# Reworked start-up: constants, weights and buffer clears split over three semaphores and overlapped with the first pipeline rounds

A Trainium2 kernel in raw Bass, reviewed for correctness before it was run.

## The reference

~~~python
import numpy as np
import jax
import jax.numpy as jnp
def _softmax(x, axis=-1):
    return jax.nn.softmax(x, axis=axis)
def _gelu(x):
    return jax.nn.gelu(x, approximate=True)
def _silu(x):
    return jax.nn.silu(x)
def _sigmoid(x):
    return jax.nn.sigmoid(x)
def _layernorm(x, axis=-1, eps=1e-05):
    m = jnp.mean(x, axis=axis, keepdims=True)
    v = jnp.var(x, axis=axis, keepdims=True)
    return (x - m) / jnp.sqrt(v + eps)
def _scatter_add(tgt, idx, src, axis=0):
    return tgt.at[idx].add(src)
def _segment_sum(src, seg, n):
    return jax.ops.segment_sum(src, seg, n)
kernel_name = 'mk_macaron_d1_jaxref_r8_3fba7e'
def setup_inputs(seed: int=0):
    np.random.seed(seed)
    _w = jnp.asarray
    def _L0_attn_setup():
        import jax, jax.numpy as jnp
        import numpy as np
        H = 16
        W = 64
        NEG = -1000000000.0
        def _neighborhood(t, nb):
            tp = jnp.pad(t, ((0, 0), (W, W), (0, 0), (0, 0)))
            idx = jnp.arange(nb)[:, None] * W + jnp.arange(3 * W)[None, :]
            return tp[:, idx]
        key = jax.random.key(seed)
        k0, k1, k2 = jax.random.split(key, 3)
        B, N, C = (2, 512, 128)
        x = jax.random.normal(k0, (B, N, C), dtype=jnp.float32)
        w_qkv = jax.random.normal(k1, (C, 3 * C), dtype=jnp.float32) * 0.02
        w_out = jax.random.normal(k2, (C, C), dtype=jnp.float32) * 0.02
        b_out = jnp.zeros((C,), dtype=jnp.float32)
        return {'x': x, 'w_qkv': w_qkv, 'w_out': w_out, 'b_out': b_out}
    _L0_attn_in = _L0_attn_setup()
    def _L0_ffn_setup():
        import jax, jax.numpy as jnp
        import numpy as np
        H = 128
        E = 8
        B, S = (4, 256)
        key = jax.random.key(seed)
        k1, k2, k3, k4 = jax.random.split(key, 4)
        x = jax.random.normal(k1, (B, S, H), dtype=jnp.float32)
        wg = jax.random.normal(k2, (H, E), dtype=jnp.float32) * 0.02
        W = jax.random.normal(k3, (E, H, H), dtype=jnp.float32) * 0.02
        b = jax.random.normal(k4, (E, H), dtype=jnp.float32) * 0.02
        return {'x': x, 'wg': wg, 'W': W, 'b': b}
    _L0_ffn_in = _L0_ffn_setup()
    _d = {'L0_attn_x': _L0_attn_in['x'], 'L0_attn_w_qkv': _L0_attn_in['w_qkv'], 'L0_attn_w_out': _L0_attn_in['w_out'], 'L0_attn_b_out': _L0_attn_in['b_out'], 'L0_ffn_wg': _L0_ffn_in['wg'], 'L0_ffn_W': _L0_ffn_in['W'], 'L0_ffn_b': _L0_ffn_in['b']}
    _x0 = _d['L0_attn_x']
    _d['L0_attn_x'] = jax.random.normal(jax.random.fold_in(jax.random.key(seed), 1), (8, 512, 128), dtype=_x0.dtype)
    del _x0
    return _d
def reference(L0_attn_x, L0_attn_w_qkv, L0_attn_w_out, L0_attn_b_out, L0_ffn_wg, L0_ffn_W, L0_ffn_b):
    def _L0_attn_ref(x, w_qkv, w_out, b_out):
        import jax, jax.numpy as jnp
        import numpy as np
        H = 16
        W = 64
        NEG = -1000000000.0
        def _neighborhood(t, nb):
            tp = jnp.pad(t, ((0, 0), (W, W), (0, 0), (0, 0)))
            idx = jnp.arange(nb)[:, None] * W + jnp.arange(3 * W)[None, :]
            return tp[:, idx]
        B, N, C = x.shape
        Dh = C // H
        scale = Dh ** (-0.5)
        pad = W // 2
        nb = N // W
        qkv = (x @ w_qkv).reshape(B, N, 3, H, Dh)
        q, k, v = (qkv[:, :, 0], qkv[:, :, 1], qkv[:, :, 2])
        qb = q.reshape(B, nb, W, H, Dh)
        kn = _neighborhood(k, nb)
        vn = _neighborhood(v, nb)
        logits = jnp.einsum('bnqhd,bnkhd->bhnqk', qb, kn) * scale
        q_idx = jnp.arange(W)[:, None]
        k_idx = jnp.arange(3 * W)[None, :]
        rel = k_idx - W - q_idx
        win = (rel >= -pad) & (rel <= pad - 1)
        j_abs = jnp.arange(nb)[:, None, None] * W + (k_idx[None] - W)
        valid = win[None] & (j_abs >= 0) & (j_abs < N)
        logits = jnp.where(valid[None, None], logits, NEG)
        attn_local = jax.nn.softmax(logits, axis=-1)
        out_local = jnp.einsum('bhnqk,bnkhd->bnqhd', attn_local, vn).reshape(B, N, H, Dh)
        kg = k[:, ::W]
        vg = v[:, ::W]
        lg = jnp.einsum('bnhd,bghd->bhng', q, kg) * scale
        attn_g = jax.nn.softmax(lg, axis=-1)
        out_global = jnp.einsum('bhng,bghd->bnhd', attn_g, vg)
        out = (out_local + out_global).reshape(B, N, C)
        return out @ w_out + b_out
    def _L0_ffn_ref(x, wg, W, b):
        import jax, jax.numpy as jnp
        import numpy as np
        H = 128
        E = 8
        B, S = (4, 256)
        Bb, Ss, Hh = x.shape
        Ee = wg.shape[1]
        T = Bb * Ss
        C = T // Ee
        xt = x.reshape(T, Hh)
        logits = xt @ wg
        probs = jax.nn.softmax(logits, axis=-1)
        idx = jnp.argmax(probs, axis=-1)
        mask = jax.nn.one_hot(idx, Ee, dtype=xt.dtype)
        locations = jnp.cumsum(mask, axis=0) - mask
        mask = mask * (locations < C).astype(xt.dtype)
        gate = jnp.sum(probs * mask, axis=-1)
        loc_s = jnp.sum(locations * mask, axis=-1).astype(jnp.int32)
        loc_oh = jax.nn.one_hot(loc_s, C, dtype=xt.dtype)
        dispatch = mask[:, :, None] * loc_oh[:, None, :]
        combine = gate[:, None, None] * dispatch
        exp_in = jnp.einsum('tec,th->ech', dispatch, xt)
        exp_out = jnp.einsum('ech,efh->ecf', exp_in, W) + b[:, None, :]
        out = jnp.einsum('tec,ecf->tf', combine, exp_out)
        return out.reshape(Bb, Ss, Hh)
    x = L0_attn_x
    x = x + 0.5 * _L0_ffn_ref(_layernorm(x, axis=-1), L0_ffn_wg, L0_ffn_W, L0_ffn_b)
    x = x + _L0_attn_ref(_layernorm(x, axis=-1), L0_attn_w_qkv, L0_attn_w_out, L0_attn_b_out)
    x = x + 0.5 * _L0_ffn_ref(_layernorm(x, axis=-1), L0_ffn_wg, L0_ffn_W, L0_ffn_b)
    return x
_drawn_inputs = setup_inputs
def setup_inputs(seed=0):
    import zlib
    import numpy as np
    out = dict(_drawn_inputs(seed))
    spreads = {'L0_attn_b_out': (0.0, 0.1)}
    factors = {'L0_attn_w_qkv': 2.951, 'L0_attn_w_out': 2.901, 'L0_ffn_b': 8.0}
    for name, (base, spread) in spreads.items():
        noise = np.random.default_rng([zlib.crc32(name.encode()), seed]).standard_normal(out[name].shape)
        drawn = base * np.exp(spread * noise) if base else spread * noise
        out[name] = jnp.asarray(drawn.astype(out[name].dtype))
    for name, factor in factors.items():
        out[name] = (out[name] * factor).astype(out[name].dtype)
    return out
~~~

## The kernel before

This version passed the check below.

Parts that the change does not touch are left out, as marked.

~~~python
from contextlib import ExitStack
import concourse.bass as bass
from concourse import mybir
F32 = mybir.dt.float32
F16 = mybir.dt.float16
BF16 = mybir.dt.bfloat16
ALU = mybir.AluOpType
ACT = mybir.ActivationFunctionType
AX = mybir.AxisListType
P = 128
NB = 8
SEQ = 512
TILES = SEQ // P
E = 8
CAP = NB * SEQ // E
H = 16
DH = P // H
W = 64
BLOCKS = SEQ // W
HALO = W // 2
KEYS = SEQ + 2 * HALO
G = SEQ // W
C4 = H // 4
ROUTES = TILES * 2 * E
TERMS = 3
STACK = 4 * DH * TERMS
SCALE = float(DH) ** -0.5
EPS = 1e-5
NEG = -1.0e9
VW = DH + 1
IDENT = 0
TRI = IDENT + P
ONES = TRI + P
MASKS = ONES + P
HEADS = MASKS + 3 * W
FIRST = HEADS + H
NCONST = FIRST + E
USES = {
# ... lines 39 to 45 left out
def build(nc, x, w_q, w_k, w_v, w_out, b_out, w_gate, w_exp, b_exp, const, out):
    x_v = x.rearrange("b (t p) c -> b p t c", p=P)
    out_v = out.rearrange("b (t p) c -> b p t c", p=P)
    with ExitStack() as ctx:
        def sb(name, shape, dt=F32):
            return ctx.enter_context(nc.sbuf_tensor(name, shape, dt))
        def sem(name):
            return ctx.enter_context(nc.semaphore(name))
        q_dram = nc.dram_tensor("q_parts", (P, TERMS, SEQ), F16).ap()
        k_dram = nc.dram_tensor("k_parts", (P, TERMS, KEYS), F16).ap()
        m_dram = nc.dram_tensor("max_parts", (H, 2, 8, 32), F16).ap()
        wq_s, wk_s, wv_s, wo_s = (sb(n, [P, P]) for n in ("wq_s", "wk_s", "wv_s", "wo_s"))
        bout_s = sb("bout_s", [P, P])
        wg_s = sb("wg_s", [P, E])
        we_s = sb("we_s", [P, E * P])
        bexp_s = sb("bexp_s", [ROUTES, 2, TILES, P])
        cst = sb("cst", [P, NCONST])
        ident = cst[:, IDENT:IDENT + P]
        heads = cst[:, HEADS:HEADS + H]
        first = cst[:, FIRST:FIRST + E]
        identb = sb("identb", [P, P], BF16)
        trib = sb("trib", [P, P], BF16)
# ... lines 68 to 96 left out
        odd = [sb(f"odd{f}", [P, TILES, P]) for f in range(2)]
        nt = sb("nt", [P, KEYS])
        qf = sb("qf", [P, SEQ])
        kf = sb("kf", [P, SEQ])
        q3 = sb("q3", [P, TERMS, SEQ], F16)
        k3 = sb("k3", [P, TERMS, KEYS], F16)
        kge = sb("kge", [P, H, G])
        xgr = sb("xgr", [P, H, G])
# ... lines 105 to 111 left out
        nmax = sb("nmax", [P, 2, 32], F16)
        qx = [sb(f"qx{i}", [P, C4, 4, SEQ], F16) for i in range(2)]
        ks = [sb(f"ks{i}", [P, C4, KEYS], F16) for i in range(2)]
        va = [sb(f"va{i}", [P, BLOCKS, H, VW]) for i in range(2)]
        pgt = [sb(f"pgt{i}", [P, SEQ]) for i in range(2)]
        vge = [sb(f"vge{i}", [P, H, DH]) for i in range(2)]
        x1b = [sb(f"x1b{i}", [P, TILES, P]) for i in range(2)]
        pr = [sb(f"pr{i}", [P, H, W]) for i in range(2)]
        osb = [sb(f"osb{i}", [P, SEQ]) for i in range(2)]
        rl = [sb(f"rl{i}", [P, H]) for i in range(2)]
        ol = [sb(f"ol{i}", [P, H, DH]) for i in range(2)]
        og = [sb(f"og{i}", [P, P]) for i in range(2)]
        bt = [sb(f"bt{i}", [P, P]) for i in range(2)]
        bank = {n: ctx.enter_context(nc.psum_tensor(f"bank_{n}", [P, 512], F32)) for n in ("T", "Y0", "Y1", "O")}
        for n in ("S0", "S1"):
            bank[n] = ctx.enter_context(nc.psum_tensor(f"bank_{n}", [P, 1024], F32))
        T, Y0, Y1, O = bank["T"], bank["Y0"], bank["Y1"], bank["O"]
        full = {n: sem(f"bank_full_{n}") for n in bank if n != "O"}
        read = {n: sem(f"bank_read_{n}") for n in bank}
        s_bank = {u: n for n in ("S0", "S1") for u in USES[n]}
        per, sems = {}, {}
        def signal(name, count):
            per[name] = count
            sems[name] = sem(name)
        consts_loaded, consts_ready, zeros_ready = (sem(n) for n in ("consts_loaded", "consts_ready", "zeros_ready"))
        signal("lexp_ready", 1)
        signal("hot_ready", 1)
        signal("gm_ready", 1)
        for f in range(3):
            signal(f"var_ready{f}", 1)
            signal(f"rstd_ready{f}", 1)
            signal(f"shift_ready{f}", 1)
            signal(f"xn_ready{f}", TILES)
        signal("x_loaded", 16)
        signal("x1_ready", TILES)
        signal("x1b_ready", 1)
        signal("q_hi_ready", 1)
        signal("k_hi_ready", 1)
        signal("q_lo_ready", 1)
        signal("k_lo_ready", 1)
        signal("q_in_dram", 16)
        signal("k_in_dram", 16)
        signal("k_stacked", 16)
        signal("q_spread", 4 * 16)
        for half in range(2):
            signal(f"max_in_dram{half}", 16)
# ... lines 158 to 166 left out
        signal("stored", 16)
        steps = {s: sem(f"dve_steps_{s}") for s in "pgabcde"}
        LAG = {"p": -1, "g": 0, "a": 0, "b": 1, "c": 2, "d": 2, "e": 3}
        class Round:
            def __init__(self, stages, i, parity):
                if "a" in stages or "e" in stages:
                    stages += "g"
                self.stages, self.i, self.parity = stages, i, parity
                self.steps = dict.fromkeys("pgabcde", 0)
                self.claims = dict.fromkeys(USES, 0)
                self.order = {n: [u for u in USES[n] if u[0] in stages] for n in USES}
            def seq(self, stage):
                return self.i - LAG[stage]
# ... lines 180 to 183 left out
            def uses_before(self, n):
                before = 0
                for s in "gabcde":
                    count = sum(u[0] == s for u in USES[n])
                    before = before + count * (self.seq(s) if s in self.stages else min(max(self.seq(s), 0), NB))
                return before
            def nth(self, name, k, stage):
                return self.seq(stage) * per[name] + k
            def ran(self, stage, back=1):
                return type(self.i) is not int or self.seq(stage) >= back
            def last(self, name, stage, back=1):
                return (self.seq(stage) - back + 1) * per[name]
            def filled(self, n, use):
                return self.position(n, use) + 1
            def emptied(self, n, use):
                return self.position(n, use) + 2
            def ffns(self):
                return slice(0 if "a" in self.stages else 1, 2 if "e" in self.stages else 1)
            def both(self):
                return "a" in self.stages and "e" in self.stages
            def claim(self, n, use):
                assert self.order[n][self.claims[n]] == use, (n, use, self.order[n][self.claims[n]])
                self.claims[n] += 1
                return self.position(n, use) + 1
            def step(self, stage, k):
                return self.seq(stage) * DVE_STEPS[stage] + k
            def mark(self, stage):
                self.steps[stage] += 1
                return self.steps[stage]
        def rounds(eng, body):
            body(Round("p", -1, 1))
            body(Round("pa", 0, 0))
            body(Round("pab", 1, 1))
            body(Round("pabcd", 2, 0))
            with eng.Fori(0, (NB - 4) // 2) as k:
                body(Round("pabcde", 2 * k + 3, 1))
                body(Round("pabcde", 2 * k + 4, 0))
            body(Round("abcde", NB - 1, 1))
            body(Round("bcde", NB, 0))
            body(Round("cde", NB + 1, 1))
            body(Round("e", NB + 2, 0))
        block = ctx.enter_context(nc.Block())
        @block.sync
        def _(sp):
            for dst, src in ((cst[:, :], const), (wg_s[:, :], w_gate), (we_s[:, :], w_exp), (wq_s[:, :], w_q), (wk_s[:, :], w_k),
                             (wv_s[:, :], w_v), (wo_s[:, :], w_out), (bout_s[:, :], b_out)):
                sp.dma_start(dst, src).then_inc(consts_loaded, 16)
            sp.wait_ge(zeros_ready, 1)
            for t in range(TILES):
                for f in range(2):
                    at = (2 * t + f) * E
                    sp.dma_start(bexp_s[at:at + E, f, t, :], b_exp).then_inc(consts_loaded, 16)
            sp.wait_ge(consts_ready, NCONSTS_READY)
            def sequence(view, i):
                return view[i] if type(i) is int else view[bass.ds(i, 1)].rearrange("b p t c -> p (b t) c")
            def load(r):
                if r.ran("p"):
                    sp.wait_ge(sems["var_ready0"], r.last("var_ready0", "p"))
                    sp.nop(nofuse=True)
                if r.ran("p", 2):
                    sp.wait_ge(sems["x1_ready"], r.last("x1_ready", "p", 2))
                    sp.nop(nofuse=True)
                sp.dma_start(x0[r.buf("p")][:, :, :], sequence(x_v, r.seq("p"))).then_inc(sems["x_loaded"], 16)
            def stack(r):
                pb = r.buf("b")
                sp.wait_ge(sems["q_lo_ready"], r.nth("q_lo_ready", 1, "b"))
                sp.nop(nofuse=True)
                sp.dma_start(q_dram, q3[:, :, :]).then_inc(sems["q_in_dram"], 16)
                sp.wait_ge(sems["k_lo_ready"], r.nth("k_lo_ready", 1, "b"))
                sp.nop(nofuse=True)
                sp.dma_start(k_dram, k3[:, :, :]).then_inc(sems["k_in_dram"], 16)
                sp.wait_ge(sems["q_in_dram"], r.nth("q_in_dram", 16, "b"))
                sp.nop(nofuse=True)
                for j in range(4):
                    sp.dma_start(qx[pb][24 * j:24 * j + 24, :, j, :], q_dram.rearrange("(c j d) t w -> j (d t) c w", c=C4, j=4)[j])\
                        .then_inc(sems["q_spread"], 16)
                sp.wait_ge(sems["k_in_dram"], r.nth("k_in_dram", 16, "b"))
                sp.nop(nofuse=True)
                sp.dma_start(ks[pb][0:STACK, :, :], k_dram.rearrange("(c jd) t w -> (jd t) c w", c=C4)).then_inc(sems["k_stacked"], 16)
            def place_max(r):
                for half in range(2):
                    sp.wait_ge(read["O"], r.emptied("O", f"b_mt{half}"))
                    sp.nop(nofuse=True)
                    sp.dma_start(m_dram[:, half, :, :], nmax[:, half, :]).then_inc(sems[f"max_in_dram{half}"], 16)
                    sp.wait_ge(sems[f"max_in_dram{half}"], r.nth(f"max_in_dram{half}", 16, "b"))
                    sp.nop(nofuse=True)
                    for j in range(4):
                        sp.dma_start(qx[r.buf("b")][STACK + j:STACK + j + 1, :, j, half * SEQ // 2:(half + 1) * SEQ // 2],
                                     m_dram.rearrange("(c j) a u q -> a j c (u q)", j=4)[half, j].unsqueeze(0))\
                            .then_inc(sems[f"max_placed{half}"], 16)
            def store(r):
                sp.wait_ge(sems["y_ready"], r.nth("y_ready", TILES, "e"))
                sp.nop(nofuse=True)
                sp.dma_start(sequence(out_v, r.seq("e")), y[:, :, :]).then_inc(sems["stored"], 16)
            def body(r):
                if "p" in r.stages:
                    load(r)
                if "b" in r.stages:
                    stack(r)
                if "b" in r.stages:
                    place_max(r)
                if "e" in r.stages:
                    store(r)
                if "b" in r.stages:
                    sp.wait_ge(sems["max_placed1"], r.nth("max_placed1", 4 * 16, "b"))
                    sp.nop(nofuse=True)
            rounds(sp, body)
            sp.wait_ge(sems["stored"], 16 * NB)
        @block.gpsimd
        def _(pool):
            nc.gpsimd.memset(mhalf[:, :], -0.5).then_inc(consts_ready, 1)
            for i in range(2):
                nc.gpsimd.memset(va[i][:, :, :, :], 1.0).then_inc(consts_ready, 1)
            pool.wait_ge(consts_ready, NCONSTS_READY)
            def rsqrt(r, f, stage):
                pool.wait_ge(sems[f"var_ready{f}"], r.nth(f"var_ready{f}", 1, stage))
                nc.gpsimd.tensor_tensor(rstd[f][:, :], ve[f][:, :], mhalf[:, :], ALU.pow).then_inc(sems[f"rstd_ready{f}"], 1)
            def add_bias(r):
                pb = r.buf("b")
                pool.wait_ge(sems["x1_ready"], r.nth("x1_ready", TILES, "b"))
                nc.gpsimd.tensor_tensor(x1b[pb][:, :, :], x1[pb][:, :, :], bout_s[:, :].unsqueeze(1).broadcast_to([P, TILES, P]), ALU.add)\
                    .then_inc(sems["x1b_ready"], 1)
            def body(r):
                if "b" in r.stages:
                    add_bias(r)
                if "p" in r.stages:
                    rsqrt(r, 0, "p")
                if "d" in r.stages:
                    rsqrt(r, 2, "d")
                if "a" in r.stages:
                    rsqrt(r, 1, "a")
            rounds(pool, body)
        @block.tensor
        def _(pe):
            pe.wait_ge(consts_ready, NCONSTS_READY)
            pe.wait_ge(consts_loaded, 16 * 16)
            def turn(r, f, use, stage):
                pe.wait_ge(read["T"], r.claim("T", use))
                for t in range(TILES):
                    pe.wait_ge(sems[f"xn_ready{f}"], r.nth(f"xn_ready{f}", t + 1, stage))
                    last = nc.tensor.transpose(T[:, t * P:(t + 1) * P], xn[f][:, t, :], ident)
                last.then_inc(full["T"], 1)
            def gate(r):
                if "a" in r.stages:
                    pe.wait_ge(read["T"], r.emptied("T", "a_xt"))
                pe.wait_ge(read["T"], r.claim("T", "g_gate"))
                for f in range(r.ffns().start, r.ffns().stop):
                    for t in range(TILES):
                        at = (2 * t + f) * E
                        last = nc.tensor.matmul(T[:, at:at + E], xt[f][:, t * P:(t + 1) * P], wg_s[:, :], start=True, stop=True,
                                                skip_group_check=True)
                last.then_inc(full["T"], 1)
            def locations(r):
                pe.wait_ge(sems["hot_ready"], r.nth("hot_ready", 1, "g"))
                pe.wait_ge(read["T"], r.claim("T", "g_loc"))
                hb = hotb[:, :, :, :].rearrange("p t f e -> p (t f e)")
                n = 2 * E
# ... lines 341 to 351 left out
            def bias(r, f, stage):
                pe.wait_ge(read["T"], r.emptied("T", "g_gmt"))
                pe.wait_ge(read["T"], r.claim("T", stage + "_bias"))
                nc.tensor.matmul(T[:, :], gmt[:, :], bexp_s[:, f, :, :].rearrange("r t c -> r (t c)"), start=True, stop=True,
                                 skip_group_check=True).then_inc(full["T"], 1)
            def experts(r, f, stage, t):
                for n in range(2):
                    pe.wait_ge(read[f"Y{n}"], r.claim(f"Y{n}", f"{stage}_exp{t}"))
                    nc.tensor.matmul(bank[f"Y{n}"][:, :], xt[f][:, t * P:(t + 1) * P], we_s[:, n * 512:(n + 1) * 512], start=True,
                                     stop=True, skip_group_check=True).then_inc(full[f"Y{n}"], 1)
            def q_k(r):
                pe.wait_ge(read["T"], r.emptied("T", "b_nt"))
                for n, w, use in (("Y0", wq_s, "b_q"), ("Y1", wk_s, "b_k")):
                    pe.wait_ge(read[n], r.claim(n, use))
                    nc.tensor.matmul(bank[n][:, :], w[:, :], nt[:, HALO:HALO + SEQ], start=True, stop=True,
                                     skip_group_check=True).then_inc(full[n], 1)
            def values(r):
                for n in range(2):
                    pe.wait_ge(read[f"Y{n}"], r.claim(f"Y{n}", f"b_v{n}"))
                    for m in range(4):
                        at = (4 * n + m) * W
                        last = nc.tensor.matmul(bank[f"Y{n}"][:, m * P:(m + 1) * P], nt[:, at:at + P], wv_s[:, :], start=True, stop=True,
                                                skip_group_check=True)
                    last.then_inc(full[f"Y{n}"], 1)
# ... lines 376 to 388 left out
            def global_values(r):
                pe.wait_ge(sems["xgr_ready"], r.nth("xgr_ready", 1, "b"))
                pe.wait_ge(read["T"], r.claim("T", "b_vg"))
                nc.tensor.matmul(T[:, 0:P], xgr[:, :, :].rearrange("p h g -> p (h g)"), wv_s[:, :], start=True, stop=True,
                                 skip_group_check=True).then_inc(full["T"], 1)
            def logits(r, stage, n):
# ... lines 395 to 401 left out
                if n == BLOCKS // 2 and stage == "c":
                    pe.wait_ge(sems["max_placed1"], r.nth("max_placed1", 4 * 16, "c"))
                rows = STACK if stage == "b" else P
                pe.wait_ge(read[s], r.claim(s, use))
                mask = masksb[:, 1 if n == 0 else 2 if n == BLOCKS - 1 else 0, :].unsqueeze(1).broadcast_to([P, 8, W])
                for half in range(2):
                    dst = bank[s][:, half * 512:(half + 1) * 512]
                    nc.tensor.matmul(dst, identb[:, :], mask, start=True, stop=False, skip_group_check=True)
                    for c in (2 * half, 2 * half + 1):
# ... lines 411 to 443 left out
            def project(r, t):
                pe.wait_ge(read["Y1"], r.emptied("Y1", f"c_bt{t}"))
                pe.wait_ge(read["Y0"], r.claim("Y0", f"c_wo{t}"))
                nc.tensor.matmul(Y0[:, 0:P], bt[t % 2][:, :], wo_s[:, :], start=True, stop=True, skip_group_check=True)\
                    .then_inc(full["Y0"], 1)
            def body(r):
                g, a, b, c, d, e = (s in r.stages for s in "gabcde")
                if b:
# ... lines 452 to 539 left out
                    experts(r, 0, "a", 2)
                if b:
                    logits(r, "b", 4)
                if c:
                    project(r, 3)
                if a:
                    experts(r, 0, "a", 3)
                if b:
                    logits(r, "b", 5)
                    maxima_turned(r, 0)
                if e:
                    experts(r, 1, "e", 2)
                if b:
                    logits(r, "b", 6)
                    logits(r, "b", 7)
                if e:
                    experts(r, 1, "e", 3)
                if d:
                    turn(r, 2, "d_xt", "d")
                if b:
                    maxima_turned(r, 1)
            rounds(pe, body)
        @block.scalar
        def _(act):
            act.wait_ge(consts_ready, NCONSTS_READY)
            def evacuate(r, n, use, dst, src, scale=1.0):
                act.wait_ge(full[n], r.filled(n, use))
                nc.scalar.activation(dst, src, ACT.Copy, scale=scale).then_inc(read[n], 1)
            def normalise(r, f, stage, src):
                act.wait_ge(sems[f"shift_ready{f}"], r.nth(f"shift_ready{f}", 1, stage))
                for t in range(TILES):
                    nc.scalar.activation(xn[f][:, t, :], src[:, t, :], ACT.Identity, bias=shift[f][:, t:t + 1], scale=rstd[f][:, t:t + 1])\
                        .then_inc(sems[f"xn_ready{f}"], 1)
            def exp(r, n):
                use = f"c_s{n}"
                s = s_bank[use]
                act.wait_ge(full[s], r.filled(s, use))
                if n >= 2:
                    act.wait_ge(sems["weighed"], r.nth("weighed", n - 1, "c"))
                else:
                    if r.ran("c"):
                        act.wait_ge(sems["weighed"], r.last("weighed", "c"))
                nc.scalar.activation(pr[n % 2][:, :, :].rearrange("p h w -> p (h w)"), bank[s][:, :], ACT.Exp).then_inc(read[s], 1)
            def gate_exp(r):
                act.wait_ge(read["T"], r.emptied("T", "g_gate"))
                nc.scalar.activation(lexp[:, :, :, :], lsub[:, :, :, :], ACT.Exp).then_inc(sems["lexp_ready"], 1)
            def fp32_qk(r):
                evacuate(r, "Y0", "b_q", qf[:, :], Y0[:, :], scale=SCALE)
                evacuate(r, "Y1", "b_k", kf[:, :], Y1[:, :])
            def higher_parts(r):
                if r.ran("b"):
                    act.wait_ge(sems["q_in_dram"], r.last("q_in_dram", "b"))
                if r.ran("b"):
                    act.wait_ge(sems["k_in_dram"], r.last("k_in_dram", "b"))
                act.wait_ge(read["Y0"], r.emptied("Y0", "b_q"))
                nc.scalar.activation(q3[:, 0:3:2, :], qf[:, :].unsqueeze(1).broadcast_to([P, 2, SEQ]), ACT.Copy).then_inc(sems["q_hi_ready"], 1)
                act.wait_ge(read["Y1"], r.emptied("Y1", "b_k"))
                nc.scalar.activation(k3[:, 0:2, HALO:HALO + SEQ], kf[:, :].unsqueeze(1).broadcast_to([P, 2, SEQ]), ACT.Copy)\
                    .then_inc(sems["k_hi_ready"], 1)
            def global_tokens(r):
                act.wait_ge(read["T"], r.emptied("T", "b_nt"))
                nc.scalar.activation(xgr[:, :, :], nt[:, HALO:HALO + SEQ:W].unsqueeze(1).broadcast_to([P, H, G]), ACT.Copy)\
                    .then_inc(sems["xgr_ready"], 1)
            def values(r):
                for n in range(2):
                    evacuate(r, f"Y{n}", f"b_v{n}", va[r.buf("b")][:, 4 * n:4 * n + 4, :, 0:DH],
                             bank[f"Y{n}"][:, :].rearrange("p (n h d) -> p n h d", n=4, h=H))
            def global_exp(r):
                act.wait_ge(read["T"], r.emptied("T", "b_lg"))
                nc.scalar.activation(lge[:, :, :], lgs[:, :, :], ACT.Exp).then_inc(sems["lge_ready"], 1)
            def pair(r, t):
                act.wait_ge(sems["weighed"], r.nth("weighed", 2 * t + 2, "c"))
                nc.scalar.activation(osb[t % 2][:, :], O[:, :], ACT.Copy).then_inc(read["O"], 1)
            def body(r):
                p, g, a, b, c, d = (s in r.stages for s in "pgabcd")
                if b:
                    evacuate(r, "T", "b_nt", nt[:, HALO:HALO + SEQ], T[:, :])
                if c:
                    exp(r, 0)
# ... lines 619 to 646 left out
                    exp(r, 5)
                    exp(r, 6)
                    evacuate(r, "Y1", "c_bt0", bt[0][:, :], Y1[:, 0:P])
                    pair(r, 2)
                if b:
                    evacuate(r, "T", "b_pgt", pgt[r.buf("b")][:, :], T[:, :])
                if c:
                    exp(r, 7)
                    evacuate(r, "Y1", "c_bt1", bt[1][:, :], Y1[:, 0:P])
                    pair(r, 3)
                if p:
                    normalise(r, 0, "p", x0[r.buf("p")])
                if c:
                    evacuate(r, "Y1", "c_bt2", bt[0][:, :], Y1[:, 0:P])
                    evacuate(r, "Y1", "c_bt3", bt[1][:, :], Y1[:, 0:P])
                if d:
                    normalise(r, 2, "d", x2)
                if a:
                    normalise(r, 1, "a", x1[r.buf("a")])
                if d:
                    evacuate(r, "T", "d_xt", xt[1][:, :], T[:, :])
            rounds(act, body)
        @block.vector
        def _(dve):
            nc.vector.memset(bexp_s[:, :, :, :], 0.0).then_inc(zeros_ready, 1)
            for i in range(2):
                nc.vector.memset(qx[i][:, :, :, :], 0.0).then_inc(consts_ready, 1)
                nc.vector.memset(ks[i][0:STACK, :, :], 0.0).then_inc(consts_ready, 1)
                nc.vector.memset(ks[i][STACK:P, :, :], 1.0).then_inc(consts_ready, 1)
            nc.vector.memset(k3[:, :, :], 0.0).then_inc(consts_ready, 1)
            nc.vector.memset(nt[:, :], 0.0).then_inc(consts_ready, 1)
            nc.vector.memset(carry[:, :, :], 0.0).then_inc(consts_ready, 1)
            nc.vector.memset(hotb[:, :, :, :], 0.0).then_inc(consts_ready, 1)
            nc.vector.memset(lsub[:, :, :, :], 0.0).then_inc(consts_ready, 1)
            nc.vector.memset(gm_all[:, :], 0.0).then_inc(consts_ready, 1)
            for n in bank:
                nc.vector.memset(bank[n][:, :], 0.0).then_inc(read[n], 1)
            dve.wait_ge(consts_loaded, 16 * 16)
            nc.vector.tensor_copy(identb[:, :], cst[:, IDENT:IDENT + P]).then_inc(consts_ready, 1)
            nc.vector.tensor_copy(trib[:, :], cst[:, TRI:TRI + P]).then_inc(consts_ready, 1)
            nc.vector.tensor_copy(onesb[:, :], cst[:, ONES:ONES + P]).then_inc(consts_ready, 1)
            nc.vector.tensor_copy(masksb[:, :, :].rearrange("p m w -> p (m w)"), cst[:, MASKS:MASKS + 3 * W]).then_inc(consts_ready, 1)
            dve.wait_ge(consts_ready, NCONSTS_READY)
            def statistics(r, f, stage, src):
                for t in range(TILES):
                    last = nc.vector.bn_stats(st[f][:, t, :], src[:, t, :])
                last.then_inc(steps[stage], 1)
                dve.wait_ge(steps[stage], r.step(stage, r.mark(stage)))
                dve.nop(nofuse=True)
                for t in range(TILES):
                    last = nc.vector.bn_aggr(mv[f][:, t, :], st[f][:, t, :])
                last.then_inc(steps[stage], 1)
                dve.wait_ge(steps[stage], r.step(stage, r.mark(stage)))
                nc.vector.tensor_scalar(ve[f][:, :], mv[f][:, :, 1], EPS, None, ALU.add).then_inc(sems[f"var_ready{f}"], 1)
            def shifts(r, f, stage):
                dve.wait_ge(sems[f"rstd_ready{f}"], r.nth(f"rstd_ready{f}", 1, stage))
                nc.vector.scalar_tensor_tensor(out=shift[f][:, :], in0=mv[f][:, :, 0], scalar=-1.0, in1=rstd[f][:, :], op0=ALU.mult,
                                               op1=ALU.mult).then_inc(sems[f"shift_ready{f}"], 1)
            def rows(r, ap):
                return ap.rearrange("p t f e -> p (t f) e") if r.both() else ap[:, :, r.ffns().start, :]
            def columns(r, ap):
                return ap.rearrange("p t f -> p (t f)") if r.both() else ap[:, :, r.ffns().start]
            def each(r, ap):
                return columns(r, ap).unsqueeze(2).broadcast_to([P, TILES * (1 + r.both()), E])
            def tiles(r, ap):
                return ap.rearrange("p t f e -> p t (f e)") if r.both() else ap[:, :, r.ffns().start, :]
            def route(r):
                g = rows(r, T[:, 0:ROUTES].rearrange("p (t f e) -> p t f e", f=2, e=E))
# ... lines 715 to 718 left out
            def choose(r):
                weights = first.unsqueeze(1).broadcast_to([P, TILES * (1 + r.both()), E])
                dve.wait_ge(sems["lexp_ready"], r.nth("lexp_ready", 1, "g"))
                nc.vector.tensor_reduce(columns(r, lsum), rows(r, lexp), AX.X, ALU.add).then_inc(steps["g"], 1)
                a = r.mark("g")
                nc.vector.scalar_tensor_tensor(out=rows(r, top), in0=rows(r, lexp), scalar=1.0, in1=weights, op0=ALU.is_ge,
                                               op1=ALU.mult).then_inc(steps["g"], 1)
                b = r.mark("g")
# ... lines 727 to 734 left out
            def keep(r):
# ... lines 736 to 746 left out
                nc.vector.scalar_tensor_tensor(out=rows(r, gm), in0=rows(r, top), scalar=0.5, in1=each(r, prob),
                                               op0=ALU.mult, op1=ALU.mult).then_inc(sems["gm_ready"], 1)
            def residual(r, f, stage, src):
                dve.wait_ge(full["T"], r.filled("T", f"{stage}_bias"))
                nc.vector.tensor_tensor(acc[f][:, :, :], T[:, :].rearrange("p (t c) -> p t c", t=TILES), src[:, :, :], ALU.add)\
                    .then_inc(read["T"], 1)
            def combine(r, f, stage, t, dst, done):
                dve.wait_ge(read["T"], r.emptied("T", f"{stage}_bias"))
                marks = {}
                for e in range(E):
                    n = f"Y{e // 4}"
                    if e % 4 == 0:
                        dve.wait_ge(full[n], r.filled(n, f"{stage}_exp{t}"))
                    src = bank[n][:, (e % 4) * P:(e % 4 + 1) * P]
                    if e == 5:
                        dve.wait_ge(read["Y0"], r.emptied("Y0", f"{stage}_exp{t}"))
                    elif e >= 2:
                        dve.wait_ge(steps[stage], r.step(stage, marks[e - 2]))
                    if e == 1:
                        ins = nc.vector.tensor_scalar(odd[f][:, t, :], src, gm[:, t, f, e:e + 1], None, ALU.mult)
                    else:
                        s = (odd if e % 2 else acc)[f]
                        ins = nc.vector.scalar_tensor_tensor(out=s[:, t, :], in0=src, scalar=gm[:, t, f, e:e + 1], in1=s[:, t, :],
                                                             op0=ALU.mult, op1=ALU.add)
                    if e % 4 == 3:
                        ins.then_inc(read[n], 1)
                    else:
                        ins.then_inc(steps[stage], 1)
                        marks[e] = r.mark(stage)
                dve.wait_ge(steps[stage], r.step(stage, marks[6]))
                dve.wait_ge(read["Y1"], r.emptied("Y1", f"{stage}_exp{t}"))
                nc.vector.tensor_tensor(dst[:, t, :], acc[f][:, t, :], odd[f][:, t, :], ALU.add).then_inc(sems[done], 1)
            def lower_parts(r):
                dve.wait_ge(sems["q_hi_ready"], r.nth("q_hi_ready", 1, "b"))
# ... lines 781 to 840 left out
            def combine_out(r, t):
                if t == 0 and r.ran("e"):
                    dve.wait_ge(sems["stored"], r.last("stored", "e"))
                combine(r, 1, "e", t, y, "y_ready")
            def body(r):
                p, g, a, b, c, d, e = (s in r.stages for s in "pgabcde")
                if g:
                    route(r)
# ... lines 849 to 907 left out
                    combine(r, 0, "a", 3, x1[r.buf("a")], "x1_ready")
                    layernorm_x1(r)
                if d:
                    shifts(r, 2, "d")
                if b:
                    block_max(r, 5)
                if a:
                    shifts(r, 1, "a")
                if b:
                    query_max(r, 0)
                    block_max(r, 6)
                if e:
                    combine_out(r, 2)
                if b:
                    block_max(r, 7)
                if e:
                    combine_out(r, 3)
                if b:
                    query_max(r, 1)
                for s, n in DVE_STEPS.items():
                    assert s not in r.stages or r.steps[s] == n, (s, r.steps[s])
            rounds(dve, body)
DVE_STEPS = {"p": 2, "g": 7, "a": 26, "b": 3, "c": 4, "d": 2, "e": 24}
NCONSTS_READY = 3 + 16
def constants(np):
    c = np.zeros((P, NCONST), np.float32)
    k = np.arange(P)[:, None]
    c[:, IDENT:IDENT + P] = np.eye(P)
    c[:, TRI:TRI + P] = k < np.arange(P)[None]
    c[:, ONES:ONES + P] = 1.0
    band = (k >= np.arange(W)[None]) & (k - np.arange(W)[None] <= W - 1)
    inside = [k >= 0, k >= HALO, k < P - HALO]
    for m in range(3):
        c[:, MASKS + m * W:MASKS + (m + 1) * W] = np.where(band & inside[m], 0.0, NEG)
    c[:, HEADS:HEADS + H] = k // DH == np.arange(H)[None]
    c[:, FIRST:FIRST + E] = E - np.arange(E)
    return c
def kernel(**inputs):
    import numpy as np
    import concourse.bacc as bacc
    from concourse.bass_utils import run_bass_kernel_spmd
    a = {k: np.asarray(v) for k, v in inputs.items()}
    w_qkv = a["L0_attn_w_qkv"]
    arrays = {
        "x": a["L0_attn_x"],
        "w_q": w_qkv[:, 0:P], "w_k": w_qkv[:, P:2 * P], "w_v": w_qkv[:, 2 * P:3 * P],
        "w_out": a["L0_attn_w_out"],
        "b_out": np.broadcast_to(a["L0_attn_b_out"], (P, P)),
        "w_gate": a["L0_ffn_wg"],
        "w_exp": a["L0_ffn_W"].transpose(2, 0, 1).reshape(P, E * P),
        "b_exp": a["L0_ffn_b"],
        "const": constants(np),
    }
    nc = bacc.Bacc("TRN2", target_bir_lowering=False, num_devices=1)
    arrays = {f"in_{n}": np.ascontiguousarray(v) for n, v in arrays.items()}
    aps = [nc.dram_tensor(n, v.shape, mybir.dt.from_np(v.dtype), kind="ExternalInput").ap() for n, v in arrays.items()]
    out = nc.dram_tensor("out", (NB, SEQ, P), F32, kind="ExternalOutput").ap()
# ... lines 965 to 968 left out
~~~

## The change

The change shortens the prologue of the software-pipelined kernel. Only the constant table and a few small clears now gate the first round. Weight DMAs are issued behind the first load of x, and the large attention buffers are cleared on GpSimd one parity at a time, just ahead of the round that first uses them. The initial PSUM clears shrink to eight columns in every bank except O, and `rounds` gains hooks that run a wait or a start-up step before a given prologue round.

~~~diff
--- before.py
+++ after.py
@@ -132,9 +132,11 @@
         per, sems = {}, {}
         def signal(name, count):
             per[name] = count
             sems[name] = sem(name)
-        consts_loaded, consts_ready, zeros_ready = (sem(n) for n in ("consts_loaded", "consts_ready", "zeros_ready"))
+        consts_loaded, weights_loaded, consts_ready, zeros_ready = (
+            sem(n) for n in ("consts_loaded", "weights_loaded", "consts_ready", "zeros_ready"))
+        buffers_ready = [sem(f"buffers_ready{i}") for i in range(2)]
         signal("lexp_ready", 1)
         signal("hot_ready", 1)
         signal("gm_ready", 1)
         for f in range(3):
@@ -209,32 +211,32 @@
                 return self.seq(stage) * DVE_STEPS[stage] + k
             def mark(self, stage):
                 self.steps[stage] += 1
                 return self.steps[stage]
-        def rounds(eng, body):
-            body(Round("p", -1, 1))
-            body(Round("pa", 0, 0))
-            body(Round("pab", 1, 1))
-            body(Round("pabcd", 2, 0))
+        def rounds(eng, body, first={}):
+            for stages, i in (("p", -1), ("pa", 0), ("pab", 1), ("pabcd", 2)):
+                if i in first:
+                    first[i]()
+                body(Round(stages, i, i % 2))
             with eng.Fori(0, (NB - 4) // 2) as k:
                 body(Round("pabcde", 2 * k + 3, 1))
                 body(Round("pabcde", 2 * k + 4, 0))
-            body(Round("abcde", NB - 1, 1))
-            body(Round("bcde", NB, 0))
-            body(Round("cde", NB + 1, 1))
-            body(Round("e", NB + 2, 0))
+            for stages, i in (("abcde", NB - 1), ("bcde", NB), ("cde", NB + 1), ("e", NB + 2)):
+                body(Round(stages, i, i % 2))
         block = ctx.enter_context(nc.Block())
         @block.sync
         def _(sp):
-            for dst, src in ((cst[:, :], const), (wg_s[:, :], w_gate), (we_s[:, :], w_exp), (wq_s[:, :], w_q), (wk_s[:, :], w_k),
-                             (wv_s[:, :], w_v), (wo_s[:, :], w_out), (bout_s[:, :], b_out)):
-                sp.dma_start(dst, src).then_inc(consts_loaded, 16)
-            sp.wait_ge(zeros_ready, 1)
-            for t in range(TILES):
-                for f in range(2):
-                    at = (2 * t + f) * E
-                    sp.dma_start(bexp_s[at:at + E, f, t, :], b_exp).then_inc(consts_loaded, 16)
-            sp.wait_ge(consts_ready, NCONSTS_READY)
+            sp.dma_start(cst[:, :], const).then_inc(consts_loaded, 16)
+            def weights():
+                for dst, src in ((wg_s, w_gate), (we_s, w_exp)):
+                    sp.dma_start(dst[:, :], src).then_inc(weights_loaded, 16)
+                sp.wait_ge(zeros_ready, 1)
+                for t in range(TILES):
+                    for f in range(2):
+                        at = (2 * t + f) * E
+                        sp.dma_start(bexp_s[at:at + E, f, t, :], b_exp).then_inc(weights_loaded, 16)
+                for dst, src in ((wq_s, w_q), (wk_s, w_k), (wv_s, w_v), (wo_s, w_out), (bout_s, b_out)):
+                    sp.dma_start(dst[:, :], src).then_inc(weights_loaded, 16)
             def sequence(view, i):
                 return view[i] if type(i) is int else view[bass.ds(i, 1)].rearrange("b p t c -> p (b t) c")
             def load(r):
                 if r.ran("p"):
@@ -286,16 +288,26 @@
                     store(r)
                 if "b" in r.stages:
                     sp.wait_ge(sems["max_placed1"], r.nth("max_placed1", 4 * 16, "b"))
                     sp.nop(nofuse=True)
-            rounds(sp, body)
+            def buffers(i):
+                sp.wait_ge(buffers_ready[i], 4 + 2 * (i == 0))
+                sp.nop(nofuse=True)
+            rounds(sp, body, {0: weights, 1: lambda: buffers(0), 2: lambda: buffers(1)})
             sp.wait_ge(sems["stored"], 16 * NB)
         @block.gpsimd
         def _(pool):
             nc.gpsimd.memset(mhalf[:, :], -0.5).then_inc(consts_ready, 1)
-            for i in range(2):
-                nc.gpsimd.memset(va[i][:, :, :, :], 1.0).then_inc(consts_ready, 1)
+            nc.gpsimd.memset(bexp_s[:, :, :, :], 0.0).then_inc(zeros_ready, 1)
             pool.wait_ge(consts_ready, NCONSTS_READY)
+            def clear(i):
+                if i == 0:
+                    nc.gpsimd.memset(nt[:, :], 0.0).then_inc(buffers_ready[i], 1)
+                    nc.gpsimd.memset(k3[:, :, :], 0.0).then_inc(buffers_ready[i], 1)
+                nc.gpsimd.memset(va[i][:, :, :, :], 1.0).then_inc(buffers_ready[i], 1)
+                nc.gpsimd.memset(ks[i][0:STACK, :, :], 0.0).then_inc(buffers_ready[i], 1)
+                nc.gpsimd.memset(ks[i][STACK:P, :, :], 1.0).then_inc(buffers_ready[i], 1)
+                nc.gpsimd.memset(qx[i][:, :, :, :], 0.0).then_inc(buffers_ready[i], 1)
             def rsqrt(r, f, stage):
                 pool.wait_ge(sems[f"var_ready{f}"], r.nth(f"var_ready{f}", 1, stage))
                 nc.gpsimd.tensor_tensor(rstd[f][:, :], ve[f][:, :], mhalf[:, :], ALU.pow).then_inc(sems[f"rstd_ready{f}"], 1)
             def add_bias(r):
@@ -311,13 +323,16 @@
                 if "d" in r.stages:
                     rsqrt(r, 2, "d")
                 if "a" in r.stages:
                     rsqrt(r, 1, "a")
-            rounds(pool, body)
+            def first_b():
+                clear(1)
+                pool.wait_ge(weights_loaded, 15 * 16)
+            rounds(pool, body, {0: lambda: clear(0), 1: first_b})
         @block.tensor
         def _(pe):
             pe.wait_ge(consts_ready, NCONSTS_READY)
-            pe.wait_ge(consts_loaded, 16 * 16)
+            pe.wait_ge(consts_loaded, 16)
             def turn(r, f, use, stage):
                 pe.wait_ge(read["T"], r.claim("T", use))
                 for t in range(TILES):
                     pe.wait_ge(sems[f"xn_ready{f}"], r.nth(f"xn_ready{f}", t + 1, stage))
@@ -557,9 +572,13 @@
                 if d:
                     turn(r, 2, "d_xt", "d")
                 if b:
                     maxima_turned(r, 1)
-            rounds(pe, body)
+            def buffers(i):
+                pe.wait_ge(buffers_ready[i], 4 + 2 * (i == 0))
+            def weights():
+                pe.wait_ge(weights_loaded, 15 * 16)
+            rounds(pe, body, {0: weights, 1: lambda: buffers(0), 2: lambda: buffers(1)})
         @block.scalar
         def _(act):
             act.wait_ge(consts_ready, NCONSTS_READY)
             def evacuate(r, n, use, dst, src, scale=1.0):
@@ -664,25 +683,20 @@
                 if a:
                     normalise(r, 1, "a", x1[r.buf("a")])
                 if d:
                     evacuate(r, "T", "d_xt", xt[1][:, :], T[:, :])
-            rounds(act, body)
+            def buffers(i):
+                act.wait_ge(buffers_ready[i], 4 + 2 * (i == 0))
+            rounds(act, body, {1: lambda: buffers(0), 2: lambda: buffers(1)})
         @block.vector
         def _(dve):
-            nc.vector.memset(bexp_s[:, :, :, :], 0.0).then_inc(zeros_ready, 1)
-            for i in range(2):
-                nc.vector.memset(qx[i][:, :, :, :], 0.0).then_inc(consts_ready, 1)
-                nc.vector.memset(ks[i][0:STACK, :, :], 0.0).then_inc(consts_ready, 1)
-                nc.vector.memset(ks[i][STACK:P, :, :], 1.0).then_inc(consts_ready, 1)
-            nc.vector.memset(k3[:, :, :], 0.0).then_inc(consts_ready, 1)
-            nc.vector.memset(nt[:, :], 0.0).then_inc(consts_ready, 1)
             nc.vector.memset(carry[:, :, :], 0.0).then_inc(consts_ready, 1)
             nc.vector.memset(hotb[:, :, :, :], 0.0).then_inc(consts_ready, 1)
             nc.vector.memset(lsub[:, :, :, :], 0.0).then_inc(consts_ready, 1)
             nc.vector.memset(gm_all[:, :], 0.0).then_inc(consts_ready, 1)
             for n in bank:
-                nc.vector.memset(bank[n][:, :], 0.0).then_inc(read[n], 1)
-            dve.wait_ge(consts_loaded, 16 * 16)
+                nc.vector.memset(bank[n][:, :] if n == "O" else bank[n][:, 0:E], 0.0).then_inc(read[n], 1)
+            dve.wait_ge(consts_loaded, 16)
             nc.vector.tensor_copy(identb[:, :], cst[:, IDENT:IDENT + P]).then_inc(consts_ready, 1)
             nc.vector.tensor_copy(trib[:, :], cst[:, TRI:TRI + P]).then_inc(consts_ready, 1)
             nc.vector.tensor_copy(onesb[:, :], cst[:, ONES:ONES + P]).then_inc(consts_ready, 1)
             nc.vector.tensor_copy(masksb[:, :, :].rearrange("p m w -> p (m w)"), cst[:, MASKS:MASKS + 3 * W]).then_inc(consts_ready, 1)
@@ -925,11 +939,13 @@
                 if b:
                     query_max(r, 1)
                 for s, n in DVE_STEPS.items():
                     assert s not in r.stages or r.steps[s] == n, (s, r.steps[s])
-            rounds(dve, body)
+            def buffers(i):
+                dve.wait_ge(buffers_ready[i], 4 + 2 * (i == 0))
+            rounds(dve, body, {1: lambda: buffers(0), 2: lambda: buffers(1)})
 DVE_STEPS = {"p": 2, "g": 7, "a": 26, "b": 3, "c": 4, "d": 2, "e": 24}
-NCONSTS_READY = 3 + 16
+NCONSTS_READY = 9
 def constants(np):
     c = np.zeros((P, NCONST), np.float32)
     k = np.arange(P)[:, None]
     c[:, IDENT:IDENT + P] = np.eye(P)
~~~

## The check

The check is the build for the chip, then a run in the instruction-level simulator with its race detector on. The run must end, and the outputs must be finite and agree with the reference within bounds. The ways it can end:

A. it passes
B. a data race: two accesses to the same memory (SBUF, PSUM or DRAM) that nothing orders, a PSUM bank conflict among them
C. a semaphore race: a wait that different increments can meet, or an increment or clear that is not ordered with a wait and can change what the wait sees
D. deadlock or hang: instructions wait on each other for ever, whether the build finds the cycle, the simulator stops, or the run times out
E. NaN or inf turns up in an output or on the way
F. wrong values: finite, but they differ from the reference by more than the check allows
G. a read of memory that was never written or still holds another tile's data, or an access out of bounds
H. the build refuses the kernel: no space, an operand or instruction that the hardware rules do not allow, or a check of the builder such as low-precision accumulation
I. the chip stops the program with an error

## The review, before the run

**Counts.**
- `consts_ready`: GpSimd adds 1 (`mhalf`). VectorE adds 4 clears (`carry`, `hotb`, `lsub`, `gm_all`) and 4 copies. The total is 9, and `NCONSTS_READY = 9`.
- `consts_loaded`: one DMA, and both waits are for 16.
- `weights_loaded`: 2 + 8 + 5 = 15 DMAs, and both waits are for `15 * 16`.
- `buffers_ready[0]`: `nt`, `k3`, `va`, two of `ks`, and `qx` make 6. `buffers_ready[1]` gets 4. The waits are `4 + 2 * (i == 0)`.
- Each wait asks for the full total of its semaphore, so no partial mix of increments can meet it.

**Rounds.** `i % 2` gives 1, 0, 1, 0 for -1..2 and 1, 0, 1, 0 for 7..10, the same parities as before. The parameter `first` shadows the constant slice only inside `rounds`.

**Weights.** `wg_s`, `we_s`, `bexp_s` and the projection weights are read by PE, which waits before round 0, the first round with stage a. `bout_s` is read by GpSimd in `add_bias`. Its first use is round 1, after `first_b` waits directly.

**bexp_s.** The GpSimd memset raises `zeros_ready`, and SP waits on it before the eight row DMAs. PE reads after `weights_loaded`, so the zero rows are ordered too. A second chain runs through `rstd_ready0`, the shifts, `xn_ready0` and the gate.

**Attention buffers.** Stage b first runs at round 1 with sequence 0, so it should use buffer 0. At round 2 it has sequence 1 and buffer 1.
- SP, PE, ACT and DVE wait on set 0 before round 1 and on set 1 before round 2.
- SP writes `qx` and `ks` and reads `k3`. ACT writes `nt`, `k3` and `va`. DVE works on the lower parts. PE reads `nt`, `qx`, `ks` and `va`.
- GpSimd does not use the buffers after clearing them.
- Stage c follows at round 2 on buffer 0, already covered.
- The body of `buf` is not shown. Sequence parity is consistent with handing data from b to c.

**Early loads.** SP no longer waits on `consts_ready` before loading x. `x0` is never cleared, so nothing conflicts. The second load still waits for `var_ready0`.

**Deadlock.**
- The bexp memset precedes GpSimd's first wait, so SP cannot stick on `zeros_ready`.
- `clear(0)` follows GpSimd's round -1, which needs only the first x load and the statistics.
- `clear(1)` follows GpSimd's round 0, which needs var_ready0 = 2 and var_ready1 = 1. Both come from round 0 on the other engines, and none of those waits for set 0 before round 1.
- Set 1 is awaited only at round 2. No cycle.

**PSUM clears, the place that deserves the least trust.** Only columns 0:8 of T, Y0, Y1, S0 and S1 are now written at start.
- T: the first use is the a_xt `turn`, whose four transposes fill 128 × 512. `gate` waits for `emptied("T", "a_xt")`, so the narrower gate, location and gmt uses come later, on a fully written bank.
- Y0 and Y1: the first use is `a_exp0`, 512 columns each. The 0:P uses for bt and wo read only 0:P.
- S0 and S1: each half starts with the identity × mask matmul, `start=True`, 8 × 64 = 512 columns on 128 partitions. The pair covers all 1024 columns before `full` is raised.
- O: `pair` reads `O[:, :]` and the writes there may leave gaps, but O keeps its full clear.
- Every bank still gets its one initial `read` increment, and PE's first claim waits for it.

**Hardware rules.** The clears that moved touch SBUF only, so GpSimd may do them. `ks[i][STACK:P]` starts at partition 96 and covers 32 partitions. The PSUM clears stay on VectorE in fp32. Three additional semaphores are few against the 256 that the Trainium skill's overview gives per core, of which some are reserved.

**Numerics.** The arithmetic and the initial values in SBUF are unchanged.

Chances: A 0.90, B 0.03, C 0.01, D 0.01, E 0.01, F 0.01, G 0.02, H 0.01, I 0.00.

Forecast: A

## The result

The version failed with a data race.

~~~text
RaceCondition: Serialization hazard (Pool instruction with Q7 core 6 writing SBUF partitions 96-111 then Pool instruction with Q7 core 0 writing SBUF partitions 96-111): the earlier instruction is Pool instruction #11 and engine Pool is only synchronized with Pool instructions through #5 when the current instruction issues; two Q7 cores both reading, or both writing, the same 16 SBUF partitions at the same time can corrupt data and hang the Pool engine (seen on trn2 hardware). Make the Pool engine wait for the earlier instruction's completion before it issues the current one.
Earlier instruction:
I-416 :  PL Memset out=[dt.float32@va0_set:[[1152, 128], [1, 1152]]] mode=Const constant=1065353216  update:S[buffers_ready0]++1
Current instruction:
I-418 :  PL Memset out=[dt.float16@ks0_set+221184:[[2304, 32], [1, 2304]]] mode=Const constant=15360  update:S[buffers_ready0]++1
~~~

## The repair

A later version passed the same check. Against the failing version:

~~~diff
--- before.py
+++ after.py
@@ -299,20 +299,22 @@
             nc.gpsimd.memset(mhalf[:, :], -0.5).then_inc(consts_ready, 1)
             nc.gpsimd.memset(bexp_s[:, :, :, :], 0.0).then_inc(zeros_ready, 1)
             pool.wait_ge(consts_ready, NCONSTS_READY)
             def clear(i):
                 if i == 0:
                     nc.gpsimd.memset(nt[:, :], 0.0).then_inc(buffers_ready[i], 1)
                     nc.gpsimd.memset(k3[:, :, :], 0.0).then_inc(buffers_ready[i], 1)
                 nc.gpsimd.memset(va[i][:, :, :, :], 1.0).then_inc(buffers_ready[i], 1)
                 nc.gpsimd.memset(ks[i][0:STACK, :, :], 0.0).then_inc(buffers_ready[i], 1)
+                nc.gpsimd.memset(qx[i][:, :, :, :], 0.0).then_inc(buffers_ready[i], 1)
+                pool.wait_ge(buffers_ready[i], 3 + 2 * (i == 0))
                 nc.gpsimd.memset(ks[i][STACK:P, :, :], 1.0).then_inc(buffers_ready[i], 1)
-                nc.gpsimd.memset(qx[i][:, :, :, :], 0.0).then_inc(buffers_ready[i], 1)
+                pool.wait_ge(buffers_ready[i], 4 + 2 * (i == 0))
             def rsqrt(r, f, stage):
                 pool.wait_ge(sems[f"var_ready{f}"], r.nth(f"var_ready{f}", 1, stage))
                 nc.gpsimd.tensor_tensor(rstd[f][:, :], ve[f][:, :], mhalf[:, :], ALU.pow).then_inc(sems[f"rstd_ready{f}"], 1)
             def add_bias(r):
                 pb = r.buf("b")
                 pool.wait_ge(sems["x1_ready"], r.nth("x1_ready", TILES, "b"))
                 nc.gpsimd.tensor_tensor(x1b[pb][:, :, :], x1[pb][:, :, :], bout_s[:, :].unsqueeze(1).broadcast_to([P, TILES, P]), ALU.add)\
                     .then_inc(sems["x1b_ready"], 1)
             def body(r):
~~~

## Why

The fault is in `clear`, which the change added on GpSimd. Two of its memsets differ in start partition, and nothing waits between them:

`nc.gpsimd.memset(va[i][:, :, :, :], 1.0).then_inc(buffers_ready[i], 1)`
`nc.gpsimd.memset(ks[i][STACK:P, :, :], 1.0).then_inc(buffers_ready[i], 1)`

`STACK` is 4 × 8 × 3 = 96, so the second memset covers partitions 96 to 127. The message shows it as 32 partitions of `ks0_set`. The suffix 0 on both tensors places the pair in `clear(0)`. I-416 is the `va` clear and I-418 the upper `ks` clear. The lower `ks` clear stands between them in the code.

GpSimd is eight Q7 cores. For the 128-partition `va` clear, the message has core 6 writing partitions 96-111. For the upper `ks` clear, it has core 0 writing those same partitions. The lower `ks` clear covers 0 to 95 and so does not involve 96-111.

The Trainium skill's "GPSIMD Engine Reference" says that a core starts the next Pool instruction once its own share of the last is done, while other cores may still be writing. Core 0 can therefore enter I-418 while core 6 is still in I-416. The code holds only increments there and no Pool wait. That is the message's "only synchronized with Pool instructions through #5" against an earlier instruction #11.

`va0` and `ks0` are different tensors, so no byte is written twice. The clash is over the 16 partitions, used by two cores at once. In the version before, the `ks` clears ran on VectorE, and the Pool clears printed there all started at partition 0.

The repair has three parts.

- `pool.wait_ge(buffers_ready[i], 3 + 2 * (i == 0))` stands before the upper `ks` clear. For set 0, `nt`, `k3`, `va`, lower `ks` and `qx` have been issued, and the wait asks for 5. For set 1 three have been issued, and it asks for 3. The count is reached only when every earlier clear of that set has completed on all its cores. This line removes the reported pair.
- `pool.wait_ge(buffers_ready[i], 4 + 2 * (i == 0))` after it guards the opposite order. Without it a later Pool instruction, such as `rsqrt` in round 0, could have core 6 writing 96-111 while core 0 is still in `ks`. The `var_ready0` wait in `rsqrt` concerns VectorE and does not order this.
- Moving the `qx` clear ahead puts the one offset clear last, with a wait on each side. In the old order, `qx` directly after the upper `ks` clear would have been the same hazard reversed (not run). Keeping the old order with a wait on both sides of the upper clear should also do (not run).

These waits are a cure, not a silencing: they make the engine wait for completion, as the message asks. No other line changed between the two versions, so the split of the weight DMAs, the PSUM clears and the round hooks needed no change for the check to pass.

The message identifies #11 as I-416; the evidence does not settle which Pool instruction the checker numbers #5. It also does not show whether the first wait alone would pass, since it was only run together with the second.

## On a chip

Harm is possible on a chip: the tool message says that two cores writing the same 16 partitions at once can corrupt data and hang the Pool engine, and that this was seen on trn2 hardware. The skill's GPSIMD page supports the missing order between cores, but its measured harm is a stale read, not this write against write. Whether these particular memsets would overlap in time on a chip is not shown.

## The review in hindsight

The step that fell short is "The clears that moved touch SBUF only, so GpSimd may do them. `ks[i][STACK:P]` starts at partition 96 and covers 32 partitions." It noticed the offset start, but asked only whether the access was legal. Under "Attention buffers" it had checked order between engines, buffer by buffer, and closed Pool with "GpSimd does not use the buffers after clearing them."

Two things were assumed. One was that consecutive instructions on Pool are ordered among themselves. The other was that different tensors cannot conflict. The GPSIMD page denies the first: it says consecutive Pool instructions are no barrier between the Q7 cores.

The page does not say which core serves a memset that starts at partition 96, and its general rule would give core 6. Its reach table lets core 0 address 96-111, though the page calls that table irrelevant to ordinary elementwise work. In `clear`, an offset memset stands among wider ones without a single wait, which was enough to raise a doubt and to give B more than 0.03. The counts, the parities, the weight ordering and the PSUM coverage were not contradicted: the repair leaves those lines alone and passes.

## What to carry to other kernels

When work moves from VectorE to GpSimd, check order inside the Pool stream too, since its eight cores are not ordered against each other by program order. Look for a Pool instruction whose start partition differs from that of others near it, adjacent or not, that cover some of the same partitions, even when they touch different tensors. Put a wait on the completion of the earlier instructions before it, and another before the next one that covers any of its partitions from a different start.
